# A change to a kernel

A Trainium2 kernel in Tile for eight cores. Each change is traced through the code before it is run; then its result is given, and at the end why.

## The inputs

From the reference program:

~~~python
kernel_name = 'mk_cond_resid_d1_seqx_r4_a0b8fd'
_drawn_inputs = setup_float32
def setup_float32(seed: int=0):
    np.random.seed(seed)
    _w = jnp.asarray
    def _rec_inputs():
        import jax
        import jax.numpy as jnp
        _rk = jax.random.key(0)
        x = -0.000125 + 0.9999 * jax.random.normal(jax.random.fold_in(_rk, 1), (32, 256, 256), jnp.float32)
        _lenS = 256 - jax.random.randint(jax.random.fold_in(_rk, 7), (32,), 0, max(1, 256 // 4) + 1, jnp.int32)
        _lenS2 = 256 - jax.random.randint(jax.random.fold_in(_rk, 8), (32,), 0, max(1, 256 // 4) + 1, jnp.int32)
        cond_1024 = -0.00493535 + 1.00056 * jax.random.normal(jax.random.fold_in(_rk, 11), (32, 256), jnp.float32)
        return (x, cond_1024)
    x, cond_1024 = _rec_inputs()
    def _L0_cond_setup():
        import jax, jax.numpy as jnp
        import numpy as np
        import math
        N, T, D, H = (64, 128, 256, 256)
        key = jax.random.key(0)
        k1, k2, k3, k4 = jax.random.split(key, 4)
        x = jax.random.normal(k1, (N, T, D), dtype=jnp.float32)
        h0 = jax.random.normal(k2, (N, H), dtype=jnp.float32)
        Wx = jax.random.normal(k3, (D, 4 * H), dtype=jnp.float32) / math.sqrt(D)
        Wh = jax.random.normal(k4, (H, 4 * H), dtype=jnp.float32) / math.sqrt(H)
        b = jnp.zeros((4 * H,), dtype=jnp.float32)
        return {'x': x, 'h0': h0, 'Wx': Wx, 'Wh': Wh, 'b': b}
    _L0_cond_all = _L0_cond_setup()
    _L0_cond_in = {k: v for k, v in _L0_cond_all.items() if k in ('Wx', 'Wh', 'b')}
    del _L0_cond_all
    return {'x': x, 'cond_1024': cond_1024, 'L0_cond_Wx': _L0_cond_in['Wx'], 'L0_cond_Wh': _L0_cond_in['Wh'], 'L0_cond_b': _L0_cond_in['b']}
def setup_float32(seed=0):
    import zlib
    import numpy as np
    out = dict(_drawn_inputs(seed))
    spreads = {'L0_cond_b': (0.0, 0.1)}
    factors = {'cond_1024': 4.679}
    for name, (base, spread) in spreads.items():
        noise = np.random.default_rng([zlib.crc32(name.encode()), seed]).standard_normal(out[name].shape)
        drawn = base * np.exp(spread * noise) if base else spread * noise
        out[name] = jnp.asarray(drawn.astype(out[name].dtype))
    for name, factor in factors.items():
        out[name] = (out[name] * factor).astype(out[name].dtype)
    return out
def setup_inputs():
    return {k: jnp.asarray(v).astype(jnp.bfloat16) for k, v in setup_float32(0).items()}
~~~

## The kernel

This version passes the check below.

~~~python
from concourse import mybir
import concourse.bass as bass
from concourse.masks import make_identity
BF = mybir.dt.bfloat16
F32 = mybir.dt.float32
ACT = mybir.ActivationFunctionType
ALU = mybir.AluOpType
ENG = mybir.EngineType
S, L, W = 16, 16, 20
K = W + L
R = 4
NP = L // 2
ONE = 4
KA, KB = W - 1, K - 1
TOLC, TOLH = 2.0 ** -8, 2.0 ** -5
DIRECT = 2
def input_shard_spec():
    return {
        "x": (("core_a", "core_b", "hbm"), None, None),
        "cond_1024": (("core_a", "core_b", "hbm"), None),
    }
def jof(kk):
    return (kk - W) % L
def sof(kk):
    return max(0, -((kk - W) // L))
CH = {"i": 0, "f": 2, "o": 4, "g": 6}
def kernel(tc, ins, outs):
    nc = tc.nc
    x, cond = ins["x"], ins["cond_1024"]
    wx_d, wh_d, b_d = ins["L0_cond_Wx"], ins["L0_cond_Wh"], ins["L0_cond_b"]
    out = outs[0]
    mm = nc.tensor.matmul
    act = nc.scalar.activation
    tt = nc.vector.tensor_tensor
    with (
        tc.sbuf_pool(name="const", bufs=1) as const,
        tc.sbuf_pool(name="work", bufs=2) as work,
        tc.psum_pool(name="psum", bufs=1) as psum,
    ):
        xsb = const.tile([128, 8, 256], BF, name="xsb")
        wx = const.tile([128, 2, 1024], BF, name="wx")
        wh = const.tile([128, 2, 1024], BF, name="wh")
        bia = const.tile([128, 128], BF, name="bia")
        nc.vector.memset(bia[:], 0.0)
        h0 = const.tile([R, 256], BF, name="h0")
        xo = const.tile([128, NP, 256], BF, name="xo")
        xin = x[:, :, :].flatten().rearrange("(p j d) -> p j d", p=128, j=8)
        jps = [jof(kk) % 8 for kk in range(8)]
        j0 = jps[0]
        nc.sync.dma_start(out=xsb[:, j0:j0 + 2], in_=xin[:, j0:j0 + 2])
        wxv = wx_d[:, :].rearrange("(k p) g -> p k g", p=128)
        nc.sync.dma_start(out=wx[:, :, 0:512], in_=wxv[:, :, 0:512])
        nc.sync.dma_start(out=bia[0:8], in_=b_d[:].rearrange("(m p) -> m p", p=128))
        nc.sync.dma_start(out=wx[:, :, 512:1024], in_=wxv[:, :, 512:1024])
        nc.sync.dma_start(out=xsb[:, j0 + 2:j0 + 3], in_=xin[:, j0 + 2:j0 + 3])
        nc.sync.dma_start(out=h0[:], in_=cond[:, :])
        nc.sync.dma_start(out=wh[:], in_=wh_d[:, :].rearrange("(k p) g -> p k g", p=128))
        nc.sync.dma_start(out=xsb[:, j0 + 3:8], in_=xin[:, j0 + 3:8])
        if j0 > 0:
            nc.sync.dma_start(out=xsb[:, 0:j0], in_=xin[:, 0:j0])
        xv = x[:, :, :].flatten().rearrange("(q n t d) -> t q n d", q=R * S, t=2, d=256)
        for par in range(2):
            nc.sync.dma_start(out=xo[64 * par:64 * par + 64], in_=xv[par])
        zz = const.tile([128, 384], BF, name="zz")
        nc.vector.memset(zz[:], 0.0)
        warm = const.tile([128, 1], F32, name="warm")
        act(warm[:], zz[:, 0:1], ACT.Sigmoid)
        idt = const.tile([128, 128], BF, name="idt")
        make_identity(nc, idt[:])
        sel = const.tile([128, 8, 64], BF, name="sel")
        nc.gpsimd.memset(sel[:], 0.0)
        nc.gpsimd.affine_select(
            out=sel[:], in_=sel[:], compare_op=ALU.not_equal, fill=1.0, base=0,
            pattern=[[-1, 8], [0, 64]], channel_multiplier=1,
        )
        hB = [const.tile([128, 2, 2, 2, S], BF, name=f"h{u}") for u in range(2)]
        cA = const.tile([128, 2, 2, 2, S], F32, name="cA")
        hS = const.tile([128, 2, 2, 2, S], BF, name="hS")
        cS = const.tile([128, 2, 2, 2, S], F32, name="cS")
        h0T = const.tile([128, 2, R], BF, name="h0T")
        one = const.tile([128, 1], BF, name="one")
        good = const.tile([128, 2], BF, name="good")
        goods = const.tile([128, 8, 2], BF, name="goods")
        thr = const.tile([128, 2], F32, name="thr")
        dev = const.tile([128, 2], F32, name="dev")
        flag = const.tile([1, 1], mybir.dt.int32, name="flag")
        xT = const.tile([128, 8, 2, 2, R, S], BF, name="xT")
        xwA = const.tile([128, L, 8, R, S], BF, name="xw")
        xw = [xwA[:, j] for j in range(L)]
        bT = const.tile([128, 8, 1], F32, name="bT")
        pieces = [(j // 2, 0, 128) for j in range(0, L - ONE, 2)] + [(j // 2, 64 * (j % 2), 64) for j in range(L - ONE, L)]
        osb = [const.tile([n, 256], BF, name=f"osb{u}") for u, (p, q, n) in enumerate(pieces)]
        every = [const.tile([n, 8, 256], BF, name=f"every{u}") for u, (p, q, n) in enumerate(pieces)]
        nc.vector.memset(cA[:], 0.0)
        nc.vector.memset(one[:], 1.0)
        for u in range(2):
            nc.vector.memset(hB[u][:], 0.0)
        bank = {n: psum.tile([128, 512], F32, name=f"b{n}") for n in ("f0", "f1", "i0", "i1", "g", "o")}
        pb = [psum.tile([128, 512], F32, name=f"bp{b}") for b in range(2)]
        tb = pb[1][:, 256:512]
        def gv(g, n):
            b, off = (bank[f"{n}{g}"], 0) if n in "fi" else (bank[n], 64 * g)
            return b[:, off:off + 64].rearrange("p (m r s) -> p m r s", m=2, r=2)
        px = [b[:, 0:256].rearrange("p (m q) -> p m q", m=4) for b in pb]
        def prep_mm(kk, b):
            j = jof(kk)
            for m in range(4 * b, 4 * b + 4):
                for k in range(2):
                    mm(px[b][:, m % 4, :], wx[:, k, m * 128:(m + 1) * 128], xT[:, j % 8, k, j // 8].rearrange("p r s -> p (r s)"), start=(k == 0), stop=(k == 1))
        def prep_ev(kk, b):
            dst = xw[jof(kk)][:, 4 * b:4 * b + 4].rearrange("p m r s -> p m (r s)")
            bb = bT[:, 4 * b:4 * b + 4].broadcast_to([128, 4, R * S])
            if b == 0:
                t = work.tile([128, 4, R * S], F32, name="pe0")
                nc.scalar.copy(t[:], px[0])
                nc.gpsimd.tensor_tensor(out=dst, in0=t[:], in1=bb, op=ALU.add)
            else:
                tt(out=dst, in0=px[1], in1=bb, op=ALU.add)
        def transp(jp, pt):
            for k in range(2):
                mm(pt[:, k * 128:(k + 1) * 128], xsb[:, jp, k * 128:(k + 1) * 128], idt[:], start=True, stop=True)
        def transp_ev(jp, pt, eng):
            src = pt.rearrange("p (k q h) -> p k h q", k=2, h=2)
            dst = xT[:, jp].rearrange("p k h r s -> p k h (r s)")
            if eng == "v":
                nc.vector.tensor_copy(dst, src)
            else:
                nc.scalar.copy(dst, src)
        def dummy(n, dst):
            mm(dst[:, 0:n], zz[:, 0:128], zz[:, 0:n], start=True, stop=True)
        def inj(g, kk, names):
            if kk >= K:
                return
            sg = sof(kk)
            j = jof(kk)
            for n in names:
                c = CH[n]
                dst = gv(g, n)[:, :, :, sg:S]
                if kk < DIRECT:
                    mm(dst, bia[:], sel[:, c:c + 2, 0:2 * (S - sg)], start=True, stop=False)
                    for m in range(2):
                        for k in range(2):
                            mm(gv(g, n)[:, m, :, sg:S], wx[:, k, (c + m) * 128:(c + m + 1) * 128], xT[:, j % 8, k, j // 8, 2 * g:2 * g + 2, 0:S - sg], start=False, stop=(kk == 0 and m == 1 and k == 1))
                else:
                    mm(dst, idt[:], xw[j][:, c:c + 2, 2 * g:2 * g + 2, 0:S - sg], start=True, stop=False)
        def hmm(g, kk, n):
            if kk == 0:
                return
            a = slice(sof(kk), S)
            for m in range(2):
                for k in range(2):
                    c0 = (CH[n] + m) * 128
                    mm(gv(g, n)[:, m, :, a], wh[:, k, c0:c0 + 128], hB[(kk - 1) % 2][:, k, g, :, a], start=False, stop=(k == 1 and m == 1))
        tmp = [dict(), dict()]
        def gate(g, kk, n):
            a = slice(sof(kk), S)
            t = tmp[g][n] = work.tile([128, 2, 2, S], BF if n == "o" else F32, name=f"s{n}{g}")
            act(t[:, :, :, a], gv(g, n)[:, :, :, a], ACT.Tanh if n == "g" else ACT.Sigmoid)
        def tanhc(g, kk):
            a = slice(sof(kk), S)
            t = tmp[g]["t"] = work.tile([128, 2, 2, S], BF, name=f"th{g}")
            act(t[:, :, :, a], cA[:, g, :, :, a], ACT.Tanh)
        def fc(g, kk):
            a = slice(sof(kk), S)
            t = tmp[g]["fc"] = work.tile([128, 2, 2, S], F32, name=f"fc{g}")
            tt(out=t[:, :, :, a], in0=tmp[g]["f"][:, :, :, a], in1=cA[:, g, :, :, a], op=ALU.mult)
        def ig(g, kk):
            a = slice(sof(kk), S)
            t = tmp[g]["ig"] = work.tile([128, 2, 2, S], F32, name=f"ig{g}")
            tt(out=t[:, :, :, a], in0=tmp[g]["i"][:, :, :, a], in1=tmp[g]["g"][:, :, :, a], op=ALU.mult)
        def cadd(g, kk):
            a = slice(sof(kk), S)
            tt(out=cA[:, g, :, :, a], in0=tmp[g]["fc"][:, :, :, a], in1=tmp[g]["ig"][:, :, :, a], op=ALU.add)
        def hout(g, kk):
            a = slice(sof(kk), S)
            tt(out=hB[kk % 2][:, :, g, :, a], in0=tmp[g]["o"][:, :, :, a], in1=tmp[g]["t"][:, :, :, a], op=ALU.mult)
        def piece(kk):
            j = jof(kk)
            if j < L - ONE:
                return j // 2, 64 * (j % 2), j % 2 == 1
            return (L - ONE) // 2 + j - (L - ONE), 0, True
        def out_x(kk):
            u, q, last = piece(kk)
            q0 = 64 * (jof(kk) % 2)
            mm(pb[u % 2][q:q + 64, 0:256], idt[:, q0:q0 + 64], xo[:, jof(kk) // 2], start=True, stop=False, tile_position=(0, q))
        def out_mm(kk):
            u, q, last = piece(kk)
            for k in range(2):
                mm(pb[u % 2][q:q + 64, k * 128:(k + 1) * 128], hB[kk % 2][:, k].rearrange("p g r s -> p (g r s)"), idt[:], start=False, stop=(k == 1), tile_position=(0, q))
        def out_ev(kk):
            u, q, last = piece(kk)
            src = pb[u % 2][0:pieces[u][2]]
            if kk == K - 1:
                nc.vector.tensor_copy(osb[u][:, 0:128], src[:, 0:128])
                nc.scalar.copy(osb[u][:, 128:256], src[:, 128:256])
            elif last:
                nc.scalar.copy(osb[u][:], src[:, 0:256])
        AX = mybir.AxisListType
        def flat(a):
            return a.rearrange("p a b r s -> p (a b r) s")
        def scale():
            for n, (b, tol) in enumerate(((cS, TOLC), (hS, TOLH))):
                nc.vector.tensor_reduce(out=thr[:, n:n + 1], in_=flat(b[:]), op=ALU.max, axis=AX.XY, apply_absolute_value=True)
                nc.gpsimd.tensor_scalar(out=thr[:, n:n + 1], in0=thr[:, n:n + 1], scalar1=tol, scalar2=None, op0=ALU.mult)
        def check():
            ds = [const.tile([128, 8, S - 1], F32, name=f"d{n}") for n in range(2)]
            for d, a, b in zip(ds, (cA[:], hB[KB % 2][:]), (cS[:], hS[:])):
                tt(out=d[:], in0=flat(a)[:, :, 0:S - 1], in1=flat(b)[:, :, 1:S], op=ALU.subtract)
            for n in range(2):
                nc.vector.tensor_reduce(out=dev[:, n:n + 1], in_=ds[n][:], op=ALU.max, axis=AX.XY, apply_absolute_value=True)
            tt(out=good[:], in0=thr[:], in1=dev[:], op=ALU.is_ge)
        with (
            tc.collective(replica_groups=[list(range(8))], shared_outs=[e[:] for e in every] + [goods[:]], sems=len(pieces) + 1) as col,
            tc.manual_schedule(engines={ENG.PE, ENG.Activation, ENG.DVE, ENG.Pool}),
        ):
            ov = out[:, :, :].flatten().rearrange("(R q j d) -> j q R d", R=8, q=R * S, j=L)
            def send(kk, col=col):
                u, q, last = piece(kk)
                if not last:
                    return
                p, q0, n = pieces[u]
                c = col.remote_dma_broadcast_einops(every[u][:], osb[u][:], remote_sem=col.sems[u], repeat="R p f -> S p R f")
                col.wait_inc(col.sems[u], c, acquire=[every[u][:]])
                for v in range(n // 64):
                    nc.sync.dma_start(out=ov[2 * p + q0 // 64 + v], in_=every[u][64 * v:64 * v + 64])
            for i in range(18):
                dummy(128, bank["f1"])
            for n, (b, e) in enumerate(zip(("i0", "o"), "va")):
                transp(jps[n], bank[b][:, 0:256])
                transp_ev(jps[n], bank[b][:, 0:256], e)
            for i in range(3):
                dummy(128, bank["f1"])
            def gates(g, kk):
                early = "fig" if kk < DIRECT or g == 0 else "fi"
                inj(g, kk, "g" if (g, kk) == (0, 1) else early)
                for n in "fig":
                    if n not in early:
                        inj(g, kk, n)
                    hmm(g, kk, n)
                    gate(g, kk, n)
                inj(g, kk, "o")
                hmm(g, kk, "o")
            for kk in range(K):
                pk = kk + 2 if DIRECT <= kk + 2 < L + DIRECT else None
                ek = kk + 1 if DIRECT <= kk + 1 < L + DIRECT else None
                ok = kk - 1 if kk - 1 >= W else None
                tj = jps[kk + 2] if kk + 2 < 8 else None
                gates(0, kk)
                if kk > 0:
                    if ek is not None:
                        prep_ev(ek, 1)
                    hout(1, kk - 1)
                fc(0, kk)
                ig(0, kk)
                cadd(0, kk)
                gate(0, kk, "o")
                if kk > 0 and tj is not None:
                    transp(tj, tb)
                    transp_ev(tj, tb, "a")
                gates(1, kk)
                if ok is not None:
                    out_x(ok)
                    out_mm(ok)
                elif pk is None:
                    dummy(384, pb[0])
                fc(1, kk)
                ig(1, kk)
                tanhc(0, kk)
                hout(0, kk)
                gate(1, kk, "o")
                if kk == 0:
                    transp(tj, tb)
                    mm(pb[1][:, 0:8], bia[:], idt[:, 0:8], start=True, stop=True)
                    hp = pb[1][:, 8:8 + 2 * R].rearrange("p (k r) -> p k r", k=2)
                    for k in range(2):
                        mm(hp[:, k], h0[:, k * 128:(k + 1) * 128], idt[:R, :R], start=True, stop=True)
                    transp_ev(tj, tb, "a")
                    nc.scalar.copy(bT[:, :, 0], pb[1][:, 0:8])
                    nc.scalar.copy(h0T[:], hp)
                    inj(0, 1, "fi")
                    cadd(1, kk)
                    for s in range((W - 1) // L + 1):
                        for u in range(2):
                            nc.gpsimd.tensor_copy(hB[u][:, :, :, :, s], h0T[:].rearrange("p k (g r) -> p k g r", g=2))
                if pk is not None:
                    prep_mm(pk, 0)
                    if kk == 0:
                        tanhc(1, kk)
                    prep_ev(pk, 0)
                    prep_mm(pk, 1)
                if kk > 0:
                    cadd(1, kk)
                if ok is not None:
                    out_ev(ok)
                    send(ok)
                if kk > 0:
                    tanhc(1, kk)
                if kk == KA:
                    nc.gpsimd.tensor_copy(cS[:], cA[:])
                elif kk == KA + 1:
                    nc.gpsimd.tensor_copy(hS[:], hB[KA % 2][:])
                elif kk == KA + 2:
                    scale()
            hout(1, K - 1)
            out_x(K - 1)
            out_mm(K - 1)
            out_ev(K - 1)
            send(K - 1)
            check()
            n = col.remote_dma_broadcast_einops(goods[:], good[:], remote_sem=col.sems[-1], repeat="R p f -> S p R f")
            col.wait_inc(col.sems[-1], n, acquire=[goods[:]])
            mm(pb[0][0:1, 0:16], one[:], goods[:].rearrange("p R f -> p (R f)"), start=True, stop=True)
            with nc.allow_low_precision("a count up to 2048"):
                nc.vector.tensor_reduce(out=flag[:], in_=pb[0][0:1, 0:16], op=ALU.add, axis=AX.X)
        ngood = nc.values_load(flag[0:1, 0:1], min_val=0, max_val=2048, skip_runtime_bounds_check_because="sum of 2048 zeros and ones")
        with tc.If(ngood < 2048):
            hE = hB[(K - 1) % 2]
            xj = const.tile([128, 2, 8, R, S], BF, name="xj")
            xoj = const.tile([128, 256], BF, name="xoj")
            osF = const.tile([128, NP, 256], BF, name="osF")
            evF = const.tile([128, 8, NP, 256], BF, name="evF")
            with tc.For_i(0, S):
                hN = work.tile([128, 2, 2, 2, S], BF, name="hN")
                cN = work.tile([128, 2, 2, 2, S], F32, name="cN")
                nc.vector.tensor_copy(hN[:], hE[:])
                nc.vector.tensor_copy(cN[:], cA[:])
                nc.vector.tensor_copy(hE[:, :, :, :, 0], h0T[:].rearrange("p k (g r) -> p k g r", g=2))
                nc.vector.memset(cA[:, :, :, :, 0], 0.0)
                for a in range(2):
                    nc.vector.tensor_copy(hE[:, a, :, :, 1:S], hN[:, a, :, :, 0:S - 1])
                    nc.vector.tensor_copy(cA[:, a, :, :, 1:S], cN[:, a, :, :, 0:S - 1])
                with tc.For_i(0, NP) as p:
                    nc.vector.tensor_copy(xj[:], xwA[:, bass.ds(p * 2, 2)])
                    nc.vector.tensor_copy(xoj[:], xo[:, bass.ds(p, 1)].rearrange("p o d -> p (o d)"))
                    for u in range(2):
                        kk = W + u
                        q = 64 * u
                        mm(pb[0][q:q + 64, 0:256], idt[:, q:q + 64], xoj[:], start=True, stop=False, tile_position=(0, q))
                        fF = work.tile([128, 2, 2, 2, S], F32, name="fF")
                        iF = work.tile([128, 2, 2, 2, S], F32, name="iF")
                        gF = work.tile([128, 2, 2, 2, S], F32, name="gF")
                        oF = work.tile([128, 2, 2, 2, S], BF, name="oF")
                        tF = work.tile([128, 2, 2, 2, S], BF, name="tF")
                        for n, dst in (("f", fF), ("i", iF), ("g", gF), ("o", oF)):
                            b = bank[n + "0" if n in "fi" else n][:, 0:128]
                            bv = b.rearrange("p (g m q) -> p m g q", g=2, m=2)
                            c = CH[n]
                            mm(bv, idt[:], xj[:, u, c:c + 2].rearrange("p m (g r) s -> p m g (r s)", g=2), start=True, stop=False)
                            for m in range(2):
                                for k in range(2):
                                    mm(bv[:, m], wh[:, k, (c + m) * 128:(c + m + 1) * 128], hB[(kk - 1) % 2][:, k].rearrange("p g r s -> p g (r s)"), start=False, stop=(k == 1 and m == 1))
                            act(dst[:], b.rearrange("p (g m r s) -> p g m r s", g=2, m=2, r=2), ACT.Tanh if n == "g" else ACT.Sigmoid)
                        tt(out=fF[:], in0=fF[:], in1=cA[:], op=ALU.mult)
                        tt(out=iF[:], in0=iF[:], in1=gF[:], op=ALU.mult)
                        tt(out=cA[:], in0=fF[:], in1=iF[:], op=ALU.add)
                        act(tF[:], cA[:], ACT.Tanh)
                        tt(out=hB[kk % 2][:].rearrange("p k g r s -> p g k r s"), in0=oF[:], in1=tF[:], op=ALU.mult)
                        for k in range(2):
                            mm(pb[0][q:q + 64, k * 128:(k + 1) * 128], hB[kk % 2][:, k].rearrange("p g r s -> p (g r s)"), idt[:], start=False, stop=(k == 1), tile_position=(0, q))
                    nc.scalar.copy(osF[:, bass.ds(p, 1)].rearrange("p o d -> p (o d)"), pb[0][:, 0:256])
            with tc.collective(replica_groups=[list(range(8))], shared_outs=[evF[:]], sems=1) as col:
                n = col.remote_dma_broadcast_einops(evF[:], osF[:], remote_sem=col.sems[0], repeat="R p n f -> S p R n f")
                col.wait_inc(col.sems[0], n, acquire=[evF[:]])
            of = out[:, :, :].flatten().rearrange("(R q n t d) -> t n q R d", R=8, q=R * S, t=2, d=256)
            for p in range(NP):
                for t in range(2):
                    nc.sync.dma_start(out=of[t, p], in_=evF[64 * t:64 * t + 64, :, p])
~~~

## The check

Each version is built for the chip and then run in the instruction-level simulator with its race detector on. The run must end, and the outputs must be finite and agree with the reference within bounds. A version can fail by a data race, a semaphore race, a deadlock, NaN or inf, wrong values, a read of memory that it has not written, or a refusal by the build. The simulator fills memory that was never written with NaN and refuses most reads of bytes that still belong to an earlier tile. Tile gives a tile its slot at its first write; tiles of one tag take their slots in the order in which the code first writes them, while other ready work may be reordered; a deadlock over slots is found when the kernel is built. The race detector takes semaphore waits and drains, with what follows from them, as order. Queue order serves between TensorE's matmuls and transposes, except in the row-tile case below; on another engine it does not order a compute instruction's write after an earlier compute instruction's read, whatever the distance. It also counts as data races, when nothing orders them, two engines on one PSUM bank and 32-partition quadrant, reads included; two matmuls from different row tiles of one tiling mode into one bank and quadrant; and two Pool instructions in which different Q7 cores both read or both write the same 16 partitions, the cores being counted from each operand's start partition. A wait on an engine's compute instruction covers its earlier compute instructions. Most reads of SBUF or PSUM bytes last written under another tensor's name are refused, padding included.

## Change 1, to the kernel above

~~~diff
--- before.py
+++ after.py
@@ -52,9 +52,9 @@
         nc.sync.dma_start(out=wx[:, :, 0:512], in_=wxv[:, :, 0:512])
         nc.sync.dma_start(out=bia[0:8], in_=b_d[:].rearrange("(m p) -> m p", p=128))
         nc.sync.dma_start(out=wx[:, :, 512:1024], in_=wxv[:, :, 512:1024])
+        nc.sync.dma_start(out=wh[:], in_=wh_d[:, :].rearrange("(k p) g -> p k g", p=128))
         nc.sync.dma_start(out=xsb[:, j0 + 2:j0 + 3], in_=xin[:, j0 + 2:j0 + 3])
         nc.sync.dma_start(out=h0[:], in_=cond[:, :])
-        nc.sync.dma_start(out=wh[:], in_=wh_d[:, :].rearrange("(k p) g -> p k g", p=128))
         nc.sync.dma_start(out=xsb[:, j0 + 3:8], in_=xin[:, j0 + 3:8])
         if j0 > 0:
             nc.sync.dma_start(out=xsb[:, 0:j0], in_=xin[:, 0:j0])
@@ -73,7 +73,7 @@
             out=sel[:], in_=sel[:], compare_op=ALU.not_equal, fill=1.0, base=0,
             pattern=[[-1, 8], [0, 64]], channel_multiplier=1,
         )
-        hB = [const.tile([128, 2, 2, 2, S], BF, name=f"h{u}") for u in range(2)]
+        hB = [const.tile([128, 2, 2, 2, S], BF, name=f"hst{u}") for u in range(2)]
         cA = const.tile([128, 2, 2, 2, S], F32, name="cA")
         hS = const.tile([128, 2, 2, 2, S], BF, name="hS")
         cS = const.tile([128, 2, 2, 2, S], F32, name="cS")
@@ -93,8 +93,6 @@
         every = [const.tile([n, 8, 256], BF, name=f"every{u}") for u, (p, q, n) in enumerate(pieces)]
         nc.vector.memset(cA[:], 0.0)
         nc.vector.memset(one[:], 1.0)
-        for u in range(2):
-            nc.vector.memset(hB[u][:], 0.0)
         bank = {n: psum.tile([128, 512], F32, name=f"b{n}") for n in ("f0", "f1", "i0", "i1", "g", "o")}
         pb = [psum.tile([128, 512], F32, name=f"bp{b}") for b in range(2)]
         tb = pb[1][:, 256:512]
@@ -223,6 +221,8 @@
                 col.wait_inc(col.sems[u], c, acquire=[every[u][:]])
                 for v in range(n // 64):
                     nc.sync.dma_start(out=ov[2 * p + q0 // 64 + v], in_=every[u][64 * v:64 * v + 64])
+            for u in range(2):
+                nc.vector.memset(hB[u][:], 0.0)
             for i in range(18):
                 dummy(128, bank["f1"])
             for n, (b, e) in enumerate(zip(("i0", "o"), "va")):
@@ -232,7 +232,7 @@
                 dummy(128, bank["f1"])
             def gates(g, kk):
                 early = "fig" if kk < DIRECT or g == 0 else "fi"
-                inj(g, kk, "g" if (g, kk) == (0, 1) else early)
+                inj(g, kk, early)
                 for n in "fig":
                     if n not in early:
                         inj(g, kk, n)
@@ -244,19 +244,25 @@
                 pk = kk + 2 if DIRECT <= kk + 2 < L + DIRECT else None
                 ek = kk + 1 if DIRECT <= kk + 1 < L + DIRECT else None
                 ok = kk - 1 if kk - 1 >= W else None
-                tj = jps[kk + 2] if kk + 2 < 8 else None
+                tj = jps[kk + 3] if kk + 3 < 8 else None
                 gates(0, kk)
                 if kk > 0:
-                    if ek is not None:
+                    if ek is not None and ek > DIRECT:
                         prep_ev(ek, 1)
                     hout(1, kk - 1)
                 fc(0, kk)
                 ig(0, kk)
                 cadd(0, kk)
                 gate(0, kk, "o")
-                if kk > 0 and tj is not None:
-                    transp(tj, tb)
-                    transp_ev(tj, tb, "a")
+                if kk == 1:
+                    for k in range(2):
+                        prep_mm(DIRECT, k)
+                    prep_ev(DIRECT, 0)
+                    prep_ev(DIRECT, 1)
+                    transp(jps[3], tb)
+                    transp_ev(jps[3], tb, "a")
+                elif 1 < kk < 6:
+                    transp_ev(jps[kk + 2], tb, "a")
                 gates(1, kk)
                 if ok is not None:
                     out_x(ok)
@@ -269,32 +275,28 @@
                 hout(0, kk)
                 gate(1, kk, "o")
                 if kk == 0:
-                    transp(tj, tb)
+                    transp(jps[2], tb)
                     mm(pb[1][:, 0:8], bia[:], idt[:, 0:8], start=True, stop=True)
                     hp = pb[1][:, 8:8 + 2 * R].rearrange("p (k r) -> p k r", k=2)
                     for k in range(2):
                         mm(hp[:, k], h0[:, k * 128:(k + 1) * 128], idt[:R, :R], start=True, stop=True)
-                    transp_ev(tj, tb, "a")
+                    transp_ev(jps[2], tb, "a")
                     nc.scalar.copy(bT[:, :, 0], pb[1][:, 0:8])
                     nc.scalar.copy(h0T[:], hp)
-                    inj(0, 1, "fi")
-                    cadd(1, kk)
                     for s in range((W - 1) // L + 1):
                         for u in range(2):
                             nc.gpsimd.tensor_copy(hB[u][:, :, :, :, s], h0T[:].rearrange("p k (g r) -> p k g r", g=2))
-                if pk is not None:
+                elif pk is not None:
                     prep_mm(pk, 0)
-                    if kk == 0:
-                        tanhc(1, kk)
                     prep_ev(pk, 0)
                     prep_mm(pk, 1)
-                if kk > 0:
-                    cadd(1, kk)
+                    if tj is not None:
+                        transp(tj, tb)
+                cadd(1, kk)
                 if ok is not None:
                     out_ev(ok)
                     send(ok)
-                if kk > 0:
-                    tanhc(1, kk)
+                tanhc(1, kk)
                 if kk == KA:
                     nc.gpsimd.tensor_copy(cS[:], cA[:])
                 elif kk == KA + 1:
~~~

### Trace

1. The hunks in order.
 - The `wh` load moves ahead of the `xsb[:, j0 + 2:j0 + 3]` and `h0` loads on the sync queue.
 - The state tiles `hB` are renamed from `h0`, `h1` to `hst0`, `hst1`.
 - The two `hB` memsets move from before the schedule block to its beginning, on DVE.
 - `gates` always injects `early`, so group 0 at kk=1 injects "fig".
 - `tj` becomes `jps[kk + 3]`. `prep_ev(ek, 1)` is skipped for ek=2. At kk=1 the prep of step 2 and the transpose of `jps[3]` are inserted. At kk=2..5 only an evacuation of `tb` remains there.
 - At kk=0 the transpose names `jps[2]`; `inj(0, 1, "fi")` and the prep of step 2 leave. For kk>0, `transp(tj, tb)` follows `prep_mm(pk, 1)`. `cadd(1, kk)` and `tanhc(1, kk)` become unconditional. Banks touched: pb[0], pb[1], f0, i0, g.

2. Loads. The DMAs write disjoint tiles or slices, and each reader is ordered by Tile on the tile it reads. `wh` is first read in `hmm` at kk=1. Moving a load changes only time.

3. The rename. Before it, `h0 = const.tile([R, 256], BF, name="h0")` and `hB[0]` carried one name. Does the new name lose an owner of the bytes? `hst0` is written by `memset(hB[0])` over all 256 bytes per partition, then by `hout` and the seeds; the input `h0` is written only on its R partitions by its DMA and read as `h0[:, k * 128:...]` against `idt[:R, :R]`. Each read is of bytes written under its own name. If the shared name meant a shared slot, the rename gives each its own: growth of at most 512 bytes per partition. The large tiles (`every` 40,960, `evF` 32,768, `xwA` 16,384, and some 4 KiB tiles) leave the 208 KiB far away.

4. The memsets. The first reads or partial writes of `hB` are `hout(0, 0)` and the Pool seeds at kk=0, both later in the traced order. The memset and `hout` are on DVE, the seeds on Pool, and Tile inserts waits for overlaps. `sof(0)` is -((-20)//16) = 2, so `hout` writes columns 2 to 15 at kk=0..3 and the seeds write columns 0 and 1. The order memset, seed holds, so the seeds survive.

5. Transposes by hand. jof(kk) = (kk+12) % 16, so `jps` = 4, 5, 6, 7, 0, 1, 2, 3. The preamble writes xT for 4 and 5, which the direct injections at kk=0 and 1 read.
 - kk=0: `transp(jps[2], tb)`, evacuated by ACT; xT[6] ready.
 - kk=1: `prep_mm(DIRECT, k)` reads xT[6]; then jps[3]=7 is transposed and evacuated; later `prep_mm(3, ...)` reads xT[7]; then `tj = jps[4]` is transposed.
 - kk=2: `transp_ev(jps[kk + 2], tb, "a")` is jps[4]=0, the one just transposed. `prep_mm(4, ...)` reads xT[0]; `tj` = jps[5].
 - kk=4: evacuates jps[6]; transposes jps[7]. kk=5: evacuates jps[7]; `tj` is None since 5+3=8.
 - kk=6 onward: `prep_mm(8)` uses j=4, jp 4, half 0, written already.
 Every index meets its producer one place earlier. No stale `tb` is evacuated.

6. Prep results. At kk=1 ek=2 is skipped by `ek > DIRECT`, and both `prep_ev(DIRECT, 0)` and `prep_ev(DIRECT, 1)` come in that trip. xw[14] is therefore complete before `inj(0, 2, ...)` reads it. At kk=2 ek=3 evacuates px[1] written at the end of kk=1. The last: kk=15 preps 17, and kk=16 evacuates it with ek=17, before the step 17 injection. `bT` is copied at kk=0 and first read at kk=1.

7. Can the late transpose spoil px[1]? `tb` is columns 256 to 511 of pb[1], px[1] columns 0 to 255. `transp` has start=True on the same bank while px[1] awaits evacuation. The Trainium skill's PSUM page says such a matmul clears the written bits, not data, over the bank. The px[1] groups have all stopped, so nothing more is to be added and the sums stay intact. At kk=0 the bias and `hp` groups are single matmuls, likewise closed.

8. Two readers of one bank. At kk=2, `prep_ev(3, 1)` is a DVE read of pb[1] and `transp_ev(jps[4], tb, "a")` an ACT read of pb[1], with no PE write between them. Formerly the `transp` lay between and ordered both. Does anything order them now? The PSUM page counts reads against reads as a collision on one bank and quadrant, so this is a real exposure. Tile's bank tracking serialises any same-bank pair of two engines within a tensor, and both are views of the one tile `pb[1]`. A same-shaped pair stands in `out_ev(K - 1)`: DVE reads `src[:, 0:128]` and ACT `src[:, 128:256]` of one bank, with no write between, under the same detector. So the ACT evacuation waits for the DVE one. The pair recurs at kk=3, 4, 5 with the same closing.

9. pb[1] at kk=1: `prep_mm(2, 1)` waits for the ACT copies of kk=0; DVE evacuates; `transp(jps[3], tb)` on PE waits for that; ACT evacuates; `prep_mm(3, 1)` waits for ACT. pb[0]: `prep_mm(3, 0)` waits for the ACT copy into `pe0`. The `pe0` tag has two slots: step 2 and step 3 take them, and step 4 waits on a Pool add already earlier in order.

10. The gates. For g=0 at kk=1, `inj(0, 1, "fig")` opens f0, i0 and g with start=True, and `hmm` closes each. In bank g, group 1's kk=0 group was closed by its `stop=(kk == 0 and ...)` earlier on PE, so clearing bits harms nothing. Group 1's "g" injection at kk=1 follows `hmm(0, 1, "g")`. No sum is still open when its bits are cleared. The removed early `inj` at kk=0 has its replacement in this call, so each of f, i, g is injected once.

11. Deadlock by fixed order? PE, ACT, DVE and Pool follow the traced order, and each wait found points to an earlier instruction. At kk=0: `fc(1, 0)`, `ig(1, 0)`, `cadd(1, 0)`, `tanhc(1, 0)`, then `hout(1, 0)` at kk=1: dependency order. The `th1` and `so1` tiles of kk=0 are last read by that `hout`, before their third allocation at kk=2. No wait runs forward.

12. Pool. `prep_ev(DIRECT, 0)` reads SBUF copies `t` and `bT`, never PSUM, from partition 0 as the seeds do, so each core stays on its own 16 partitions. No collective semaphore line changes: `sems=len(pieces) + 1` and `send` are as before.

13. Weighing. Data flow, indices and the slot order close. The riskiest new access is the unseparated DVE and ACT reading of pb[1] at kk=2..5, closed by Tile's serialising of same-bank pairs, with `out_ev` at K-1 as a like pair. The forecast is a pass, with the remaining doubt on that pair.

Verdict before the run: it passes the check (chance of passing: 88 in 100).

### Result

The version passed the check.

## Why change 1 passed

A near version deadlocked:

~~~text
concourse.bass_interp.DeadlockException: Deadlock detected!
Tile h0_135 (needed by I-185, InstMemset from kernel.py::225) is waiting for a slot of tag 'h0' (without tag= or offset=, a tile's tag is its name) of pool 'const' (bufs=1); all of that tag's slots are held by h0_108.
If the tiles on a line above must be live at the same time, raise bufs= for their tag or give some of them another tag.
Core 0, ins I-186, InstMemset from kernel.py::225 deadlocked waiting for instruction I-185, InstMemset from kernel.py::225 to start in instruction I-186
[cut]
~~~

From that version to this one:

~~~diff
--- before.py
+++ after.py
@@ -74,5 +74,5 @@
             pattern=[[-1, 8], [0, 64]], channel_multiplier=1,
         )
-        hB = [const.tile([128, 2, 2, 2, S], BF, name=f"h{u}") for u in range(2)]
+        hB = [const.tile([128, 2, 2, 2, S], BF, name=f"hst{u}") for u in range(2)]
         cA = const.tile([128, 2, 2, 2, S], F32, name="cA")
         hS = const.tile([128, 2, 2, 2, S], BF, name="hS")
~~~

The easiest place to break was the moved memset of `hB[0]`. In `const` (`bufs=1`) a tile's tag is its name, a rule the message states. Under the old name `h{u}`, `hB[0]` shared tag `h0` with the load tile `h0 = const.tile([R, 256], BF, name="h0")`, so its first write needs that slot freed.

The last reads of the load tile are the matmuls `mm(hp[:, k], h0[...], idt[:R, :R], ...)` at kk=0. In the near version the memset stands first for DVE inside `tc.manual_schedule`, and `transp_ev(jps[0], ..., "v")` is behind it on DVE. `xT` of `jps[0]` then never arrives, the injections of kk=0 cannot finish (their `wx` matmuls read it), and PE never reaches the `hp` matmuls. The message fits: `h0_135`, needed by memset I-185, waits while `h0_108` holds the slot, and the second memset I-186 waits behind I-185. The circle through DVE and PE is read from the code; the message names only the slot and the two memsets.

`name=f"hst{u}"` gives the state tiles their own tags, so the memset waits for no reader. In the kernel before the change the name was shared too, but the memsets stood outside the manual schedule; likely the scheduler could delay them past the `hp` matmuls while `transp_ev` went ahead.

The trace in hindsight. The trace reached the pass without the deciding point. Step 3 raised the shared slot only conditionally and used it for a byte count; step 11 claimed that no wait runs forward without testing the tags of the moved memsets, although that claim holds for this version because of the rename. The recounted figures stand: `sof(0)` is 2, `jps` is 4, 5, 6, 7, 0, 1, 2, 3, and the ten `every` tiles take 40,960 bytes per partition. The doubt of steps 8 and 13, DVE and ACT both reading `pb[1]` at kk=2 to 5, is settled for the checker by the pass; on a chip it is not run.

To carry over. When the first write of a tile moves into a manually scheduled block, list every tile of its tag in that pool, and check that the old holder's last reader does not depend on work queued behind that write on the same engine.
